# Whole ViT layer (patch embedding, gated attention, top-1 expert FFN) as one hand-synchronised five-engine kernel

A Trainium2 kernel in raw Bass, reviewed for correctness before it was run.

## The reference

~~~python
import numpy as np
import jax
import jax.numpy as jnp
def _softmax(x, axis=-1):
    return jax.nn.softmax(x, axis=axis)
def _gelu(x):
    return jax.nn.gelu(x, approximate=True)
def _silu(x):
    return jax.nn.silu(x)
def _sigmoid(x):
    return jax.nn.sigmoid(x)
def _layernorm(x, axis=-1, eps=1e-05):
    m = jnp.mean(x, axis=axis, keepdims=True)
    v = jnp.var(x, axis=axis, keepdims=True)
    return (x - m) / jnp.sqrt(v + eps)
def _scatter_add(tgt, idx, src, axis=0):
    return tgt.at[idx].add(src)
def _segment_sum(src, seg, n):
    return jax.ops.segment_sum(src, seg, n)
kernel_name = 'mk_vit_tower_postln_d1_tok_img1024_r4_de017f'
def setup_inputs(seed: int=0):
    np.random.seed(seed)
    _w = jnp.asarray
    def _rec_inputs():
        import jax
        import jax.numpy as jnp
        _rk = jax.random.key(seed)
        x = -0.000222058 + 0.999998 * jax.random.normal(jax.random.fold_in(_rk, 1), (32, 3, 64, 64), jnp.float32)
        return x
    x = _rec_inputs()
    def _L0_tok_setup():
        import jax, jax.numpy as jnp
        import numpy as np
        IMG, PS, C, OUT = (64, 16, 3, 256)
        NP = IMG // PS
        IN_FEAT = C * PS * PS
        key = jax.random.key(seed)
        k1, k2, k3, k4 = jax.random.split(key, 4)
        x = jax.random.normal(k1, (128, C, IMG, IMG), dtype=jnp.float32)
        W = jax.random.normal(k2, (OUT, IN_FEAT), dtype=jnp.float32) / np.sqrt(IN_FEAT)
        b = jax.random.normal(k3, (OUT,), dtype=jnp.float32) * 0.01
        pos_emb = jax.random.normal(k4, (NP * NP, OUT), dtype=jnp.float32)
        return {'x': x, 'W': W, 'b': b, 'pos_emb': pos_emb}
    _L0_tok_all = _L0_tok_setup()
    _L0_tok_in = {k: v for k, v in _L0_tok_all.items() if k in ('W', 'b', 'pos_emb')}
    del _L0_tok_all
    def _L0_attn_setup():
        import jax, jax.numpy as jnp
        import numpy as np
        B, T, H = (32, 128, 256)
        L = 128
        E = 512
        S = 128
        SQRT_S = float(np.sqrt(S))
        EPS = 1e-05
        def _rope(x):
            half = x.shape[-1] // 2
            pos = jnp.arange(x.shape[1], dtype=x.dtype)
            inv_freq = 10000.0 ** (jnp.arange(half, dtype=x.dtype) / half)
            sinusoid = pos[:, None] * inv_freq[None, :]
            sin = jnp.sin(sinusoid)[None, :, None, :]
            cos = jnp.cos(sinusoid)[None, :, None, :]
            x1, x2 = jnp.split(x, 2, axis=-1)
            return jnp.concatenate([x1 * cos - x2 * sin, x2 * cos + x1 * sin], axis=-1)
        key = jax.random.key(seed)
        ks = jax.random.split(key, 9)
        return {'x': jax.random.normal(ks[0], (B, T, H), jnp.float32), 'ln_w': jnp.ones((H,), jnp.float32), 'ln_b': jnp.zeros((H,), jnp.float32), 'uv_w': jax.random.normal(ks[1], (2 * E + S, H), jnp.float32) * 0.02, 'uv_b': jnp.zeros((2 * E + S,), jnp.float32), 'gamma': jax.random.uniform(ks[2], (2, S), jnp.float32), 'beta': jax.random.uniform(ks[3], (2, S), jnp.float32), 'w': jax.random.uniform(ks[4], (2 * L - 1,), jnp.float32), 'o_w': jax.random.normal(ks[5], (H, E), jnp.float32) * 0.02, 'o_b': jnp.zeros((H,), jnp.float32)}
    _L0_attn_all = _L0_attn_setup()
    _L0_attn_in = {k: v for k, v in _L0_attn_all.items() if k in ('ln_w', 'ln_b', 'uv_w', 'uv_b', 'gamma', 'beta', 'w', 'o_w', 'o_b')}
    del _L0_attn_all
    def _L0_ffn_setup():
        import jax, jax.numpy as jnp
        import numpy as np
        B, S, H, E, DFF = (4, 1024, 256, 8, 1024)
        key = jax.random.key(seed)
        k0, k1, k2, k3 = jax.random.split(key, 4)
        hidden_states = jax.random.normal(k0, (B, S, H), dtype=jnp.float32)
        gate_w = jax.random.normal(k1, (E, H), dtype=jnp.float32) * 0.02
        w1 = jax.random.normal(k2, (E, H, DFF), dtype=jnp.float32) * 0.02
        b1 = jnp.zeros((E, DFF), dtype=jnp.float32)
        w2 = jax.random.normal(k3, (E, DFF, H), dtype=jnp.float32) * 0.02
        b2 = jnp.zeros((E, H), dtype=jnp.float32)
        return {'hidden_states': hidden_states, 'gate_w': gate_w, 'w1': w1, 'b1': b1, 'w2': w2, 'b2': b2}
    _L0_ffn_all = _L0_ffn_setup()
    _L0_ffn_in = {k: v for k, v in _L0_ffn_all.items() if k in ('gate_w', 'w1', 'b1', 'w2', 'b2')}
    del _L0_ffn_all
    return {'x': x, 'L0_tok_W': _L0_tok_in['W'], 'L0_tok_b': _L0_tok_in['b'], 'L0_tok_pos_emb': _L0_tok_in['pos_emb'], 'L0_attn_ln_w': _L0_attn_in['ln_w'], 'L0_attn_ln_b': _L0_attn_in['ln_b'], 'L0_attn_uv_w': _L0_attn_in['uv_w'], 'L0_attn_uv_b': _L0_attn_in['uv_b'], 'L0_attn_gamma': _L0_attn_in['gamma'], 'L0_attn_beta': _L0_attn_in['beta'], 'L0_attn_w': _L0_attn_in['w'], 'L0_attn_o_w': _L0_attn_in['o_w'], 'L0_attn_o_b': _L0_attn_in['o_b'], 'L0_ffn_gate_w': _L0_ffn_in['gate_w'], 'L0_ffn_w1': _L0_ffn_in['w1'], 'L0_ffn_b1': _L0_ffn_in['b1'], 'L0_ffn_w2': _L0_ffn_in['w2'], 'L0_ffn_b2': _L0_ffn_in['b2']}
def reference(x, L0_tok_W, L0_tok_b, L0_tok_pos_emb, L0_attn_ln_w, L0_attn_ln_b, L0_attn_uv_w, L0_attn_uv_b, L0_attn_gamma, L0_attn_beta, L0_attn_w, L0_attn_o_w, L0_attn_o_b, L0_ffn_gate_w, L0_ffn_w1, L0_ffn_b1, L0_ffn_w2, L0_ffn_b2):
    import jax
    import jax.numpy as jnp
    def _L0_tok_ref(x, W, b, pos_emb):
        import jax, jax.numpy as jnp
        import numpy as np
        IMG, PS, C, OUT = (64, 16, 3, 256)
        NP = IMG // PS
        IN_FEAT = C * PS * PS
        B = x.shape[0]
        p = x.reshape(B, C, NP, PS, NP, PS).transpose(0, 1, 2, 4, 3, 5)
        p = p.transpose(0, 2, 3, 1, 4, 5)
        p = p.reshape(B, NP * NP, IN_FEAT)
        out = jnp.einsum('bnf,of->bno', p, W) + b + pos_emb
        return out
    def _L0_attn_ref(x, ln_w, ln_b, uv_w, uv_b, gamma, beta, w, o_w, o_b):
        import jax, jax.numpy as jnp
        import numpy as np
        B, T, H = (32, 128, 256)
        L = 128
        E = 512
        S = 128
        SQRT_S = float(np.sqrt(S))
        EPS = 1e-05
        def _rope(x):
            half = x.shape[-1] // 2
            pos = jnp.arange(x.shape[1], dtype=x.dtype)
            inv_freq = 10000.0 ** (jnp.arange(half, dtype=x.dtype) / half)
            sinusoid = pos[:, None] * inv_freq[None, :]
            sin = jnp.sin(sinusoid)[None, :, None, :]
            cos = jnp.cos(sinusoid)[None, :, None, :]
            x1, x2 = jnp.split(x, 2, axis=-1)
            return jnp.concatenate([x1 * cos - x2 * sin, x2 * cos + x1 * sin], axis=-1)
        Tq = x.shape[1]
        shortcut = x
        mu = jnp.mean(x, axis=-1, keepdims=True)
        var = jnp.mean(jnp.square(x - mu), axis=-1, keepdims=True)
        xn = (x - mu) / jnp.sqrt(var + EPS) * ln_w + ln_b
        uv = jax.nn.silu(xn @ uv_w.T + uv_b)
        u, v, base = (uv[..., :E], uv[..., E:2 * E], uv[..., 2 * E:])
        base = base[:, :, None, :] * gamma[None, None] + beta
        base = _rope(base)
        q, k = (base[:, :, 0, :], base[:, :, 1, :])
        qk = jnp.einsum('bis,bjs->bij', q, k)
        rel = jnp.arange(Tq)[None, :] - jnp.arange(Tq)[:, None] + (L - 1)
        bias = w[rel]
        kernel = jnp.square(jax.nn.relu(qk / SQRT_S + bias[None]))
        out = u * jnp.einsum('bij,bje->bie', kernel, v)
        return out @ o_w.T + o_b + shortcut
    def _L0_ffn_ref(hidden_states, gate_w, w1, b1, w2, b2):
        import jax, jax.numpy as jnp
        import numpy as np
        B, S, H, E, DFF = (4, 1024, 256, 8, 1024)
        b, s, h = hidden_states.shape
        x = hidden_states.reshape(-1, h)
        gate_logits = x @ gate_w.T
        gate_probs = jax.nn.softmax(gate_logits, axis=-1)
        expert_idx = jnp.argmax(gate_probs, axis=-1)
        expert_w = jnp.take_along_axis(gate_probs, expert_idx[:, None], axis=1)[:, 0]
        out = jnp.zeros_like(x)
        n_experts = w1.shape[0]
        for e in range(n_experts):
            ye = jax.nn.relu(x @ w1[e] + b1[e]) @ w2[e] + b2[e]
            sel = (expert_idx == e)[:, None]
            out = out + jnp.where(sel, ye * expert_w[:, None], 0.0)
        return out.reshape(b, s, h)
    h = _L0_tok_ref(x, L0_tok_W, L0_tok_b, L0_tok_pos_emb)
    h = _layernorm(h + _L0_attn_ref(h, L0_attn_ln_w, L0_attn_ln_b, L0_attn_uv_w, L0_attn_uv_b, L0_attn_gamma, L0_attn_beta, L0_attn_w, L0_attn_o_w, L0_attn_o_b), axis=-1)
    h = _layernorm(h + _L0_ffn_ref(h, L0_ffn_gate_w, L0_ffn_w1, L0_ffn_b1, L0_ffn_w2, L0_ffn_b2), axis=-1)
    return h
_drawn_inputs = setup_inputs
def setup_inputs(seed=0):
    import zlib
    import numpy as np
    out = dict(_drawn_inputs(seed))
    spreads = {'L0_attn_ln_w': (1.0, 0.6),
     'L0_attn_ln_b': (0.0, 0.8),
     'L0_attn_uv_b': (0.0, 0.323),
     'L0_attn_o_b': (0.0, 0.8),
     'L0_ffn_b1': (0.0, 0.8),
     'L0_ffn_b2': (0.0, 0.407)}
    factors = {'L0_tok_b': 7.069, 'L0_attn_gamma': 23.673, 'L0_attn_beta': 8.0, 'L0_attn_w': 53.33}
    for name, (base, spread) in spreads.items():
        noise = np.random.default_rng([zlib.crc32(name.encode()), seed]).standard_normal(out[name].shape)
        drawn = base * np.exp(spread * noise) if base else spread * noise
        out[name] = jnp.asarray(drawn.astype(out[name].dtype))
    for name, factor in factors.items():
        out[name] = (out[name] * factor).astype(out[name].dtype)
    return out
~~~

## The kernel

A first version; none has passed the check yet.

The kernel runs patch embedding, the gated attention unit and the top-1 mixture-of-experts FFN for 512 tokens in one launch, with explicit semaphores between the engines. Expert weights stream into SBUF slots while attention runs, and two of the slots first hold the embedding, UV and output weights. Tokens are sorted by expert with a one-hot matmul and each expert processes a 128-row chunk at its offset. Later experts overwrite the overrun of earlier ones in `sorted_out`, and up to three extra chunks serve crowded experts. An indirect gather then returns the rows to token order for the last layer norm.

~~~python
from contextlib import ExitStack
import numpy as np
import concourse.bass as bass
from concourse import mybir
ALU = mybir.AluOpType
ACT = mybir.ActivationFunctionType
F32 = mybir.dt.float32
BF16 = mybir.dt.bfloat16
I32 = mybir.dt.int32
U32 = mybir.dt.uint32
AX_X = mybir.AxisListType.X
P = 128
IMAGES, TOK, PATCH, CH, SIDE = 32, 16, 16, 3, 4
N = IMAGES * TOK
TILES = N // P
FEAT = CH * PATCH * PATCH
FK = FEAT // P
H = 256
HK = H // P
E_DIM = 512
EK = E_DIM // P
S = 128
UV = 2 * E_DIM + S
EXP = 8
DFF = 1024
DK = DFF // P
BIAS_LEN = 128
EPS = 1e-5
CHUNK = 128
MORE = sum(1 for c in range(1, N) if c * CHUNK + 1 <= N)
MAXC = N // CHUNK - 1
WCOLS = HK * DFF + DK * H
COLS = {}
_at = 0
for _name, _n in (("ln_w", HK), ("ln_b", HK), ("u_b", EK), ("base_b", 1), ("base_b_sw", 1), ("gamma", 2), ("beta", 2),
                  ("gamma_sw", 2), ("beta_sw", 2), ("b1", EXP * DK)):
    COLS[_name] = (_at, _n)
    _at += _n
NCOLS = _at
CONSTS = {}
_at = 0
for _name, _n in (("ident", P), ("block", P), ("cos", TOK), ("sin", TOK), ("rev", EXP), ("thr", EXP * MAXC),
                  ("expert", EXP * MAXC), ("nth", MORE * EXP * MAXC)):
    CONSTS[_name] = (_at, _n)
    _at += _n
NCONSTS = _at
def constant_table():
    t = np.zeros((P, NCONSTS), np.float32)
    def put(name, value):
        a, n = CONSTS[name]
        t[:, a:a + n] = value
    put("ident", np.eye(P))
    i = np.arange(P)
    put("block", i[:, None] // TOK == i[None, :] // TOK)
    half = S // 2
    inv = (10000.0 ** (np.arange(half) / half)).astype(np.float32)
    angle = (np.arange(TOK, dtype=np.float32)[None, :] * inv[:, None]).astype(np.float32)
    put("cos", np.concatenate([np.cos(angle), np.cos(angle)]))
    put("sin", np.concatenate([-np.sin(angle), np.sin(angle)]))
    put("rev", (EXP - np.arange(EXP))[None, :])
    put("thr", np.tile(CHUNK * (1 + np.arange(MAXC)), EXP)[None, :])
    put("expert", np.repeat(np.arange(EXP), MAXC)[None, :])
    put("nth", np.repeat(1 + np.arange(MORE), EXP * MAXC)[None, :])
    return t
def build(nc, xT, wT, uvT, owT, gateT, expw, cols_d, rows_d, pos_d, biasT_d, b2_d, const_d, out):
    ctx = ExitStack()
    with ctx:
        def sb(name, shape, dt=F32):
            return ctx.enter_context(nc.sbuf_tensor(name, shape, dt))
        def sem(name):
            return ctx.enter_context(nc.semaphore(name))
        bank = [ctx.enter_context(nc.psum_tensor(f"bank{i}", [P, 512], F32)) for i in range(8)]
        sorted_out = nc.dram_tensor("sorted_out", [N + CHUNK, H], F32, kind="Internal")
        slots = sb("slots", [P, EXP, WCOLS])
        w_emb = slots[:, 6, 0:FK * H].rearrange("p (k n) -> p k n", k=FK)
        w_uv = slots[:, 6, FK * H:FK * H + HK * UV].rearrange("p (k n) -> p k n", k=HK)
        x_in = slots[:, 7, 0:FK * N].rearrange("p (k n) -> p k n", k=FK)
        w_o = slots[:, 7, FK * N:FK * N + EK * H].rearrange("p (k n) -> p k n", k=EK)
        def w1(slot):
            return slots[:, slot, 0:HK * DFF].rearrange("p (k n) -> p k n", k=HK)
        def w2(slot):
            return slots[:, slot, HK * DFF:WCOLS].rearrange("p (k n) -> p k n", k=DK)
        cols = sb("cols", [P, NCOLS])
        rows = sb("rows", [P, 2 * H + E_DIM])
        tok_b, o_b, v_b = rows[:, 0:H], rows[:, H:2 * H], rows[:, 2 * H:]
        pos = sb("pos", [P, H])
        rel_bias = sb("rel_bias", [P, P])
        gate = sb("gate", [P, HK, EXP])
        const = sb("const", [P, NCONSTS])
        def col(name, i=0, n=1):
            return cols[:, COLS[name][0] + i:COLS[name][0] + i + n]
        def con(name, rows_=P):
            a, n = CONSTS[name]
            return const[0:rows_, a:a + n]
        ident = con("ident")
        iota = sb("iota", [P, N])
        upper = sb("upper", [P, P], BF16)
        ones = sb("ones", [P, P], BF16)
        minus_half = sb("minus_half", [P, 1])
        h = sb("h", [P, TILES, H])
        z = sb("z", [P, TILES, H])
        xn = sb("xn", [P, TILES, H])
        xnT = sb("xnT", [P, HK, N])
        uT = sb("uT", [P, EK, N])
        v = sb("v", [P, TILES, E_DIM])
        rotary = sb("rotary", [P, 6, N])
        base = rotary[:, 0:2, :]
        qk = rotary[:, 2:4, :]
        qk_sw = rotary[:, 4:6, :]
        b2 = rotary[:, 0:4, :].rearrange("p a n -> p (a n)").rearrange("p (e h) -> p e h", e=EXP)
        yc = rotary[:, 4, :].rearrange("p (b h) -> p b h", b=2)
        att = sb("att", [P, TILES, P])
        h2 = sb("h2", [P, TILES, H])
        h2T = sb("h2T", [P, TILES, HK, P])
        xs = sb("xs", [P, HK, N + CHUNK])
        xc = sb("xc", [P, 2, HK, CHUNK])
        by_token = xn
        result = xnT[:, :, :].rearrange("p k n -> p (k n)").rearrange("p (t h) -> p t h", t=TILES)
        onehot = uT
        hid = v[:, :, :].rearrange("p t e -> p (t e)").rearrange("p (b k c) -> p b k c", b=2, k=DK)
        b1_more = sb("b1_more", [P, MORE, DK])
        b2_more = sb("b2_more", [P, MORE, H])
        stats = sb("stats", [P, 3, TILES, 6])
        mv = sb("mv", [P, 3, TILES, 2])
        vare = sb("vare", [P, 3, TILES])
        rstd = sb("rstd", [P, 3, TILES])
        logit = sb("logit", [P, TILES, EXP])
        top = sb("top", [P, TILES])
        ntop = sb("ntop", [P, TILES])
        expl = sb("expl", [P, TILES, EXP])
        expsum = sb("expsum", [P, TILES])
        weight = sb("weight", [P, TILES])
        cand = sb("cand", [P, TILES, EXP])
        first = sb("first", [P, TILES])
        chosen = sb("chosen", [P, TILES, EXP])
        chosen_b = sb("chosen_b", [P, TILES * EXP], BF16)
        cnt = sb("cnt", [P, EXP, TILES])
        incl = sb("incl", [P, EXP, TILES])
        excl = sb("excl", [P, EXP, TILES])
        zero32 = sb("zero32", [P, EXP * TILES])
        rank = sb("rank", [P, TILES, EXP])
        slot = sb("slot", [P, TILES])
        slot_u = sb("slot_u", [P, TILES], U32)
        total = sb("total", [1, EXP])
        over = sb("over", [1, EXP, MAXC])
        place = sb("place", [1, EXP * MAXC])
        from_a = sb("from_a", [1, EXP, MAXC])
        end = sb("end", [1, EXP])
        pick = sb("pick", [1, 2, MORE, EXP * MAXC])
        pick2 = sb("pick2", [1, 2, MORE, EXP * MAXC])
        meta_f = sb("meta_f", [1, 16])
        meta = sb("meta", [1, 16], I32)
        M_MORE, M_EXPERT, M_FROM = EXP, EXP + 1, EXP + 1 + MORE
        in_x = [sem(f"in_x{k}") for k in range(FK)]
        in_const = sem("in_const")
        in_cols = sem("in_cols")
        in_rows = sem("in_rows")
        in_uv = sem("in_uv")
        in_ow = sem("in_ow")
        in_gate = sem("in_gate")
        in_b2 = sem("in_b2")
        in_w = [sem(f"in_w{e}") for e in range(EXP)]
        made_const = sem("made_const")
        posb_ready = sem("posb_ready")
        emb_done = sem("emb_done")
        h_ready = sem("h_ready")
        z0_ready = sem("z0_ready")
        stats_done = sem("stats_done")
        mv_ready = sem("mv_ready")
        vare_ready = sem("vare_ready")
        rstd_ready = sem("rstd_ready")
        xn_ready = sem("xn_ready")
        xnT_done = sem("xnT_done")
        xnT_ready = sem("xnT_ready")
        v_done = sem("v_done")
        vpre_ready = sem("vpre_ready")
        v_ready = sem("v_ready")
        base_done = sem("base_done")
        base_ready = sem("base_ready")
        affine_ready = sem("affine_ready")
        rope_a = sem("rope_a")
        rope_b = sem("rope_b")
        qk_ready = sem("qk_ready")
        u_done = sem("u_done")
        u_ready = sem("u_ready")
        score_done = sem("score_done")
        biased = sem("biased")
        clipped = sem("clipped")
        att_ready = sem("att_ready")
        av_done = sem("av_done")
        gated = sem("gated")
        o_done = sem("o_done")
        z_ready = sem("z_ready")
        h2_ready = sem("h2_ready")
        h2T_done = sem("h2T_done")
        h2T_ready = sem("h2T_ready")
        logit_done = sem("logit_done")
        route = sem("route")
        ntop_ready = sem("ntop_ready")
        exp_ready = sem("exp_ready")
        chosen_ready = sem("chosen_ready")
        rank_done = sem("rank_done")
        slot_ready = sem("slot_ready")
        onehot_ready = sem("onehot_ready")
        meta_ready = sem("meta_ready")
        sort_done = sem("sort_done")
        xs_ready = sem("xs_ready")
        xc_ready = sem("xc_ready")
        hid_done = sem("hid_done")
        hid_ready_a = sem("hid_ready_a")
        hid_ready_d = sem("hid_ready_d")
        b_more = sem("b_more")
        yc_done = sem("yc_done")
        yc_ready = sem("yc_ready")
        stored = sem("stored")
        fetched = [sem(f"fetched{t}") for t in range(TILES)]
        mixed = sem("mixed")
        out_ready = sem("out_ready")
        out_stored = sem("out_stored")
        block = ctx.enter_context(nc.Block())
        def tile(t):
            return slice(t * P, (t + 1) * P)
        def emb_bank(t):
            return bank[(0, 1, 6, 7)[t]][:, 0:H]
        def xnT_bank(t):
            return bank[2 + t // 2][:, (t % 2) * H:(t % 2 + 1) * H].rearrange("p (k n) -> p k n", k=HK)
        def v_bank(t):
            return bank[4 + t % 2][:, :]
        base_bank = bank[6]
        def u_bank(m):
            return bank[(7, 0, 1, 2)[m]][:, :]
        def score_bank(t):
            return bank[3][:, tile(t)]
        def av_bank(t):
            return bank[4 + t % 2][:, :]
        def o_bank(t):
            return bank[(6, 6, 0, 0)[t]][:, (t % 2) * H:(t % 2 + 1) * H]
        def h2T_bank(t):
            return bank[(7, 7, 1, 1)[t]][:, (t % 2) * H:(t % 2 + 1) * H].rearrange("p (k n) -> p k n", k=HK)
        logit_bank = bank[2][:, 0:TILES * EXP]
        rank_bank = bank[2][:, 64:64 + TILES * EXP]
        cnt_bank = bank[2][:, 128:128 + TILES * EXP]
        def sort_bank(m):
            return bank[3 + m][:, :]
        def hid_bank(n, half):
            return bank[(5, 6, 7, 0)[2 * (n % 2) + half]]
        def yc_bank(n):
            return bank[1 + n % 2][:, 0:H]
        @block.sync
        def _(sp):
            for k in range(FK):
                sp.dma_start(x_in[:, k, :], xT[:, k, :]).then_inc(in_x[k], 16)
            sp.dma_start(w_uv, uvT).then_inc(in_uv, 16)
            sp.dma_start(w_o, owT).then_inc(in_ow, 16)
            for e in range(6):
                sp.dma_start(slots[:, e, :], expw[e]).then_inc(in_w[e], 16)
            sp.wait_ge(u_done, EK)
            sp.dma_start(slots[:, 6, :], expw[6]).then_inc(in_w[6], 16)
            sp.wait_ge(score_done, TILES)
            sp.dma_start(rotary[:, 0:4, :].rearrange("p a n -> p (a n)"), b2_d.partition_broadcast(P)).then_inc(in_b2, 16)
            sp.wait_ge(o_done, TILES)
            sp.dma_start(slots[:, 7, :], expw[7]).then_inc(in_w[7], 16)
            sp.wait_ge(meta_ready, 1)
            more = sp.value_load(meta[0:1, M_MORE:M_MORE + 1], min_val=0, max_val=MORE)
            for m in range(MORE):
                with sp.If(more > m):
                    e = sp.value_load(meta[0:1, M_EXPERT + m:M_EXPERT + m + 1], min_val=0, max_val=EXP - 1)
                    sp.wait_ge(yc_done, m + 1)
                    sp.dma_start(slots[:, m, :], expw[bass.ds(e, 1)].rearrange("a p n -> (a p) n"))\
                        .then_inc(in_w[m], 16)
            for n in range(EXP):
                start = sp.value_load(meta[0:1, n:n + 1], min_val=0, max_val=N)
                sp.wait_ge(yc_ready, n + 1)
                if n:
                    sp.wait_ge(stored, 16 * n)
                sp.dma_start(sorted_out[bass.ds(start, CHUNK), :], yc[:, n % 2, :]).then_inc(stored, 16)
            for m in range(MORE):
                n = EXP + m
                with sp.If(more > m):
                    start = sp.value_load(meta[0:1, M_FROM + m:M_FROM + m + 1], min_val=0, max_val=N)
                    sp.wait_ge(yc_ready, n + 1)
                    sp.wait_ge(stored, 16 * n)
                    sp.dma_start(sorted_out[bass.ds(start, CHUNK), :], yc[:, n % 2, :]).then_inc(stored, 16)
            for t in range(TILES):
                sp.wait_ge(out_ready, t + 1)
                sp.dma_start(out[tile(t), :], result[:, t, :]).then_inc(out_stored, 16)
            sp.wait_ge(out_stored, 16 * TILES)
        @block.gpsimd
        def _(pool):
            pool.memset(ones[:, :], 1.0).then_inc(made_const, 1)
            pool.memset(minus_half[:, :], -0.5).then_inc(made_const, 1)
            pool.memset(zero32[:, :], 0.0).then_inc(made_const, 1)
            pool.memset(xs[:, :, N:], 0.0).then_inc(made_const, 1)
            pool.wait_ge(made_const, 4)
            pool.affine_select(out=upper[:, :], in_=ones[:, :], compare_op=ALU.is_gt, fill=0.0, base=0,
                               pattern=[[1, P]], channel_multiplier=-1).then_inc(made_const, 1)
            pool.iota(iota[:, :], [[1, N]], base=0, channel_multiplier=0,
                      allow_small_or_imprecise_dtypes=True).then_inc(made_const, 1)
            pool.wait_ge(in_rows, 48)
            pool.tensor_tensor(pos[:, :], pos[:, :], tok_b, ALU.add).then_inc(posb_ready, 1)
            def rsqrt(ln, t):
                i = TILES * ln + t
                pool.wait_ge(mv_ready, i + 1)
                pool.tensor_scalar(vare[:, ln, t:t + 1], mv[:, ln, t, 1:2], EPS, None, ALU.add).then_inc(vare_ready, 1)
                pool.wait_ge(vare_ready, i + 1)
                pool.tensor_tensor(rstd[:, ln, t:t + 1], vare[:, ln, t:t + 1], minus_half[:, :], ALU.pow)\
                    .then_inc(rstd_ready, 1)
            for t in range(TILES):
                rsqrt(0, t)
            for t in range(TILES):
                pool.wait_ge(h_ready, t + 1)
                pool.tensor_tensor(z[:, t, :], h[:, t, :], h[:, t, :], ALU.add).then_inc(z0_ready, 1)
                pool.wait_ge(z0_ready, 2 * t + 1)
                pool.tensor_tensor(z[:, t, :], z[:, t, :], o_b, ALU.add).then_inc(z0_ready, 1)
            for t in range(TILES):
                rsqrt(1, t)
            pool.wait_ge(meta_ready, 1)
            more = pool.value_load(meta[0:1, M_MORE:M_MORE + 1], min_val=0, max_val=MORE)
            pool.wait_ge(stored, 16 * EXP)
            for m in range(MORE):
                with pool.If(more > m):
                    pool.wait_ge(stored, 16 * (EXP + m + 1))
            for t in range(TILES):
                pool.indirect_dma_start(by_token[:, t, :], None, sorted_out[:, :],
                                        bass.IndirectOffsetOnAxis(ap=slot_u[:, t:t + 1], axis=0))\
                    .then_inc(fetched[t], 16)
            for t in range(TILES):
                rsqrt(2, t)
        @block.scalar
        def _(act):
            for k in range(FK):
                act.dma_start(w_emb[:, k, :], wT[:, k, :]).then_inc(in_x[k], 16)
            act.dma_start(const[:, :], const_d).then_inc(in_const, 16)
            act.dma_start(cols[:, :], cols_d).then_inc(in_cols, 16)
            act.dma_start(rows[:, :], rows_d.partition_broadcast(P)).then_inc(in_rows, 16)
            act.dma_start(pos[:, :], pos_d).then_inc(in_rows, 16)
            act.dma_start(rel_bias[:, :], biasT_d).then_inc(in_rows, 16)
            act.dma_start(gate[:, :, :], gateT).then_inc(in_gate, 16)
            act.wait_ge(in_cols, 16)
            def xnT_copy(t):
                act.wait_ge(xnT_done, t + 1)
                for m in range(HK):
                    act.activation(xnT[:, m, tile(t)], xnT_bank(t)[:, m, :], ACT.Identity,
                                   scale=col("ln_w", m), bias=col("ln_b", m)).then_inc(xnT_ready, 1)
            def v_silu(t):
                act.wait_ge(vpre_ready, t + 1)
                act.activation(v[:, t, :], v[:, t, :], ACT.Silu).then_inc(v_ready, 1)
            for t in range(TILES):
                xnT_copy(t)
                if t >= 2:
                    v_silu(t - 2)
            v_silu(2)
            act.wait_ge(base_done, 1)
            act.activation(base[:, 0, :], base_bank[:, :], ACT.Silu, bias=col("base_b")).then_inc(base_ready, 1)
            for a, b in ((0, S // 2), (S // 2, 0)):
                act.activation(base[b:b + S // 2, 1, :], base_bank[a:a + S // 2, :], ACT.Silu,
                               bias=cols[a:a + S // 2, COLS["base_b"][0]:COLS["base_b"][0] + 1]).then_inc(base_ready, 1)
            v_silu(3)
            act.wait_ge(base_ready, 3)
            for j in range(2):
                act.activation(qk[:, j, :], base[:, 0, :], ACT.Identity, scale=col("gamma", j), bias=col("beta", j))\
                    .then_inc(affine_ready, 1)
                act.activation(qk_sw[:, j, :], base[:, 1, :], ACT.Identity, scale=col("gamma_sw", j),
                               bias=col("beta_sw", j)).then_inc(affine_ready, 1)
            for m in range(EK):
                act.wait_ge(u_done, m + 1)
                act.activation(uT[:, m, :], u_bank(m), ACT.Silu, bias=col("u_b", m)).then_inc(u_ready, 1)
            for t in range(TILES):
                act.wait_ge(h2T_done, t + 1)
                act.activation(h2T[:, t, :, :], h2T_bank(t), ACT.Copy).then_inc(h2T_ready, 1)
            for t in range(TILES):
                act.wait_ge(ntop_ready, 1)
                act.activation(expl[:, t, :], logit[:, t, :], ACT.Exp, bias=ntop[:, t:t + 1],
                               accum_out=expsum[:, t:t + 1]).then_inc(exp_ready, 1)
            act.wait_ge(sort_done, 1)
            act.activation(xs[:, 0, 0:N], sort_bank(0), ACT.Copy).then_inc(xs_ready, 1)
            def hidden(n, b1_col):
                act.wait_ge(hid_done, 2 * n + 1)
                if n >= 2:
                    act.wait_ge(yc_done, n - 1)
                for c in range(DK // 2):
                    act.activation(hid[:, n % 2, c, :], hid_bank(n, 0)[:, c * CHUNK:(c + 1) * CHUNK], ACT.Relu,
                                   bias=b1_col(c)).then_inc(hid_ready_a, 1)
            for n in range(EXP):
                hidden(n, lambda c, n=n: col("b1", n * DK + c))
            act.wait_ge(meta_ready, 1)
            more = act.value_load(meta[0:1, M_MORE:M_MORE + 1], min_val=0, max_val=MORE)
            for m in range(MORE):
                with act.If(more > m):
                    act.wait_ge(xc_ready, EXP + m + 1)
                    hidden(EXP + m, lambda c, m=m: b1_more[:, m, c:c + 1])
        @block.tensor
        def _(pe):
            for k in range(FK):
                pe.wait_ge(in_x[k], 32)
                for t in range(TILES):
                    mm = pe.matmul(emb_bank(t), x_in[:, k, tile(t)], w_emb[:, k, :], start=(k == 0), stop=(k == FK - 1))
                    if k == FK - 1:
                        mm.then_inc(emb_done, 1)
            pe.wait_ge(in_const, 16)
            def turn_xn(t):
                pe.wait_ge(xn_ready, t + 1)
                for m in range(HK):
                    tr = pe.transpose(xnT_bank(t)[:, m, :], xn[:, t, tile(m)], ident)
                tr.then_inc(xnT_done, 1)
            def v_product(t):
                pe.wait_ge(xnT_ready, HK * (t + 1))
                if t >= 2:
                    pe.wait_ge(vpre_ready, t - 1)
                for k in range(HK):
                    mm = pe.matmul(v_bank(t), xnT[:, k, tile(t)], w_uv[:, k, E_DIM:2 * E_DIM], start=(k == 0),
                                   stop=(k == HK - 1))
                mm.then_inc(v_done, 1)
            turn_xn(0)
            turn_xn(1)
            pe.wait_ge(in_uv, 16)
            v_product(0)
            turn_xn(2)
            v_product(1)
            turn_xn(3)
            v_product(2)
            v_product(3)
            for k in range(HK):
                mm = pe.matmul(base_bank[:, :], w_uv[:, k, 2 * E_DIM:UV], xnT[:, k, :], start=(k == 0),
                               stop=(k == HK - 1))
            mm.then_inc(base_done, 1)
            for m in range(EK):
                for k in range(HK):
                    mm = pe.matmul(u_bank(m), w_uv[:, k, m * P:(m + 1) * P], xnT[:, k, :], start=(k == 0),
                                   stop=(k == HK - 1))
                mm.then_inc(u_done, 1)
            pe.wait_ge(qk_ready, 2)
            for t in range(TILES):
                pe.matmul(score_bank(t), qk[:, 1, tile(t)], qk[:, 0, tile(t)], start=True, stop=True)\
                    .then_inc(score_done, 1)
            def attend(t):
                pe.wait_ge(att_ready, t + 1)
                pe.wait_ge(v_ready, TILES)
                if t >= 2:
                    pe.wait_ge(gated, t - 1)
                for m in range(EK):
                    mm = pe.matmul(av_bank(t)[:, tile(m)], v[:, t, tile(m)], att[:, t, :], start=True, stop=True)
                mm.then_inc(av_done, 1)
            def project(t):
                pe.wait_ge(gated, t + 1)
                pe.wait_ge(in_ow, 16)
                for m in range(EK):
                    mm = pe.matmul(o_bank(t), uT[:, m, tile(t)], w_o[:, m, :], start=(m == 0), stop=(m == EK - 1))
                mm.then_inc(o_done, 1)
            def turn_h2(t):
                pe.wait_ge(h2_ready, t + 1)
                for m in range(HK):
                    tr = pe.transpose(h2T_bank(t)[:, m, :], h2[:, t, tile(m)], ident)
                tr.then_inc(h2T_done, 1)
            def logits(t):
                pe.wait_ge(h2T_ready, t + 1)
                pe.wait_ge(in_gate, 16)
                for m in range(HK):
                    mm = pe.matmul(logit_bank[:, t * EXP:(t + 1) * EXP], h2T[:, t, m, :], gate[:, m, :],
                                   start=(m == 0), stop=(m == HK - 1))
                mm.then_inc(logit_done, 1)
            attend(0)
            attend(1)
            project(0)
            attend(2)
            project(1)
            attend(3)
            project(2)
            turn_h2(0)
            project(3)
            turn_h2(1)
            logits(0)
            turn_h2(2)
            logits(1)
            turn_h2(3)
            logits(2)
            logits(3)
            pe.wait_ge(chosen_ready, 1)
            pe.wait_ge(made_const, 6)
            pe.matmul(rank_bank, upper[:, :], chosen_b[:, :], start=True, stop=True)
            pe.matmul(cnt_bank, ones[:, :], chosen_b[:, :], start=True, stop=True).then_inc(rank_done, 1)
            for m in range(HK):
                for t in range(TILES):
                    if m == 0:
                        pe.wait_ge(onehot_ready, t + 1)
                    mm = pe.matmul(sort_bank(m), h2[:, t, tile(m)], onehot[:, t, :], start=(t == 0),
                                   stop=(t == TILES - 1))
                mm.then_inc(sort_done, 1)
            def hidden(n, slot_):
                pe.wait_ge(xc_ready, n + 1)
                if n >= 2:
                    pe.wait_ge(hid_ready_a, DK // 2 * (n - 1))
                    pe.wait_ge(hid_ready_d, DK // 2 * (n - 1))
                for c in range(DK):
                    for k in range(HK):
                        mm = pe.matmul(hid_bank(n, c // 4)[:, (c % 4) * CHUNK:(c % 4 + 1) * CHUNK],
                                       w1(slot_)[:, k, c * P:(c + 1) * P], xc[:, n % 2, k, :], start=(k == 0),
                                       stop=(k == HK - 1))
                    if c % 4 == 3:
                        mm.then_inc(hid_done, 1)
            def output(n, slot_):
                if n >= 2:
                    pe.wait_ge(yc_ready, n - 1)
                for c in range(DK):
                    if c % 4 == 0:
                        pe.wait_ge(hid_ready_d if c else hid_ready_a, DK // 2 * (n + 1))
                    mm = pe.matmul(yc_bank(n), hid[:, n % 2, c, :], w2(slot_)[:, c, :], start=(c == 0),
                                   stop=(c == DK - 1))
                mm.then_inc(yc_done, 1)
            for n in range(EXP):
                pe.wait_ge(in_w[n], 16)
                hidden(n, n)
                if n:
                    output(n - 1, n - 1)
            output(EXP - 1, EXP - 1)
            more = pe.value_load(meta[0:1, M_MORE:M_MORE + 1], min_val=0, max_val=MORE)
            for m in range(MORE):
                with pe.If(more > m):
                    pe.wait_ge(in_w[m], 32)
                    hidden(EXP + m, m)
                    output(EXP + m, m)
        @block.vector
        def _(dve):
            def moments(ln, t, src):
                i = TILES * ln + t
                dve.bn_stats(stats[:, ln, t, :], src).then_inc(stats_done, 1)
                dve.wait_ge(stats_done, i + 1)
                dve.bn_aggr(mv[:, ln, t, :], stats[:, ln, t, :]).then_inc(mv_ready, 1)
            def normalise(ln, t, dst, src, done):
                dve.wait_ge(mv_ready, TILES * ln + t + 1)
                dve.wait_ge(rstd_ready, TILES * ln + t + 1)
                dve.tensor_scalar(dst, src, mv[:, ln, t, 0:1], rstd[:, ln, t:t + 1], ALU.subtract, ALU.mult)\
                    .then_inc(done, 1)
            dve.wait_ge(posb_ready, 1)
            for t in range(TILES + 1):
                if t < TILES:
                    dve.wait_ge(emb_done, t + 1)
                    dve.tensor_tensor(h[:, t, :], emb_bank(t), pos[:, :], ALU.add).then_inc(h_ready, 1)
                    dve.wait_ge(h_ready, t + 1)
                    moments(0, t, h[:, t, :])
                if t:
                    normalise(0, t - 1, xn[:, t - 1, :], h[:, t - 1, :], xn_ready)
            for t in range(TILES):
                dve.wait_ge(v_done, t + 1)
                dve.tensor_tensor(v[:, t, :], v_bank(t), v_b, ALU.add).then_inc(vpre_ready, 1)
            def over_images(name):
                return con(name).unsqueeze(1).to_broadcast([P, IMAGES, TOK])
            def by_image(ap):
                return ap.rearrange("p (i t) -> p i t", i=IMAGES)
            dve.wait_ge(in_const, 16)
            for j in range(2):
                dve.wait_ge(affine_ready, 2 * j + 1)
                dve.tensor_tensor(by_image(qk[:, j, :]), by_image(qk[:, j, :]), over_images("cos"), ALU.mult)\
                    .then_inc(rope_a, 1)
                dve.wait_ge(affine_ready, 2 * j + 2)
                dve.tensor_tensor(by_image(qk_sw[:, j, :]), by_image(qk_sw[:, j, :]), over_images("sin"), ALU.mult)\
                    .then_inc(rope_b, 1)
                dve.wait_ge(rope_a, j + 1)
                dve.wait_ge(rope_b, j + 1)
                dve.tensor_tensor(qk[:, j, :], qk[:, j, :], qk_sw[:, j, :], ALU.add).then_inc(qk_ready, 1)
            for t in range(TILES):
                dve.wait_ge(score_done, t + 1)
                dve.scalar_tensor_tensor(out=att[:, t, :], in0=score_bank(t), scalar=1.0 / float(np.sqrt(S)),
                                         in1=rel_bias[:, :], op0=ALU.mult, op1=ALU.add).then_inc(biased, 1)
                dve.wait_ge(biased, t + 1)
                dve.scalar_tensor_tensor(out=att[:, t, :], in0=att[:, t, :], scalar=0.0, in1=con("block"),
                                         op0=ALU.max, op1=ALU.mult).then_inc(clipped, 1)
                dve.wait_ge(clipped, t + 1)
                dve.tensor_tensor(att[:, t, :], att[:, t, :], att[:, t, :], ALU.mult).then_inc(att_ready, 1)
            def gate_u(t):
                dve.wait_ge(av_done, t + 1)
                dve.wait_ge(u_ready, EK)
                dve.tensor_tensor(uT[:, :, tile(t)], uT[:, :, tile(t)],
                                  av_bank(t).rearrange("p (m n) -> p m n", m=EK), ALU.mult).then_inc(gated, 1)
            def residual(t):
                dve.wait_ge(o_done, t + 1)
                dve.wait_ge(z0_ready, 2 * (t + 1))
                dve.tensor_tensor(z[:, t, :], z[:, t, :], o_bank(t), ALU.add).then_inc(z_ready, 1)
                dve.wait_ge(z_ready, t + 1)
                moments(1, t, z[:, t, :])
            gate_u(0)
            gate_u(1)
            residual(0)
            gate_u(2)
            normalise(1, 0, h2[:, 0, :], z[:, 0, :], h2_ready)
            residual(1)
            gate_u(3)
            normalise(1, 1, h2[:, 1, :], z[:, 1, :], h2_ready)
            residual(2)
            normalise(1, 2, h2[:, 2, :], z[:, 2, :], h2_ready)
            residual(3)
            normalise(1, 3, h2[:, 3, :], z[:, 3, :], h2_ready)
            step = [0]
            def then(ins):
                step[0] += 1
                ins.then_inc(route, 1)
                dve.wait_ge(route, step[0])
            def per_tile(ap):
                return ap.unsqueeze(2).to_broadcast([P, TILES, EXP])
            dve.wait_ge(logit_done, TILES)
            then(dve.tensor_copy(logit[:, :, :], logit_bank.rearrange("p (t e) -> p t e", t=TILES)))
            then(dve.tensor_reduce(top[:, :], logit[:, :, :], AX_X, ALU.max))
            then(dve.tensor_tensor(cand[:, :, :], logit[:, :, :], per_tile(top[:, :]), ALU.is_equal))
            rev = con("rev").unsqueeze(1).to_broadcast([P, TILES, EXP])
            then(dve.tensor_tensor(cand[:, :, :], cand[:, :, :], rev, ALU.mult))
            then(dve.tensor_reduce(first[:, :], cand[:, :, :], AX_X, ALU.max))
            then(dve.tensor_tensor(chosen[:, :, :], rev, per_tile(first[:, :]), ALU.is_equal))
            dve.tensor_copy(chosen_b[:, :].rearrange("p (t e) -> p t e", t=TILES), chosen[:, :, :])\
                .then_inc(chosen_ready, 1)
            dve.tensor_scalar(ntop[:, :], top[:, :], -1.0, None, ALU.mult).then_inc(ntop_ready, 1)
            dve.wait_ge(rank_done, 1)
            dve.wait_ge(made_const, 4)
            then(dve.tensor_copy(cnt[:, :, :], cnt_bank.rearrange("p (t e) -> p e t", t=TILES)))
            cnt_row = cnt[:, :, :].rearrange("p e t -> p (e t)")
            incl_row = incl[:, :, :].rearrange("p e t -> p (e t)")
            then(dve.tensor_tensor_scan(incl_row, cnt_row, zero32[:, :], 0.0, ALU.add, ALU.add))
            then(dve.tensor_tensor(excl[:, :, :], incl[:, :, :], cnt[:, :, :], ALU.subtract))
            then(dve.tensor_tensor(rank[:, :, :], rank_bank.rearrange("p (t e) -> p t e", t=TILES),
                                   excl[:, :, :].rearrange("p e t -> p t e"), ALU.add))
            then(dve.tensor_tensor(rank[:, :, :], rank[:, :, :], chosen[:, :, :], ALU.mult))
            then(dve.tensor_reduce(slot[:, :], rank[:, :, :], AX_X, ALU.add))
            dve.wait_ge(gated, TILES)
            dve.wait_ge(o_done, TILES)
            for t in range(TILES):
                dve.tensor_scalar(onehot[:, t, :], iota[:, :], slot[:, t:t + 1], None, ALU.is_equal)\
                    .then_inc(onehot_ready, 1)
            dve.tensor_copy(slot_u[:, :], slot[:, :]).then_inc(slot_ready, 1)
            by_expert = [1, EXP, MAXC]
            def spread(ap):
                return ap.unsqueeze(2).to_broadcast(by_expert)
            offs = excl[0:1, :, 0]
            thr = con("thr", 1).rearrange("p (e c) -> p e c", e=EXP)
            then(dve.tensor_tensor(end[:, :], incl[0:1, :, TILES - 1], incl[0:1, :, TILES - 1], ALU.max))
            then(dve.tensor_tensor(total[:, :], end[:, :], offs, ALU.subtract))
            then(dve.tensor_tensor(over[:, :, :], spread(total[:, :]), thr, ALU.is_gt))
            over_row = over[:, :, :].rearrange("p e c -> p (e c)")
            then(dve.tensor_tensor_scan(place[:, :], over_row, zero32[0:1, 0:EXP * MAXC], 0.0, ALU.add, ALU.add))
            then(dve.tensor_copy(meta_f[:, M_MORE:M_MORE + 1], place[:, EXP * MAXC - 1:EXP * MAXC]))
            then(dve.tensor_tensor(place[:, :], place[:, :], over_row, ALU.mult))
            then(dve.tensor_tensor(from_a[:, :, :], spread(offs), thr, ALU.add))
            then(dve.tensor_scalar(end[:, :], end[:, :], float(-CHUNK), None, ALU.add))
            then(dve.tensor_tensor(from_a[:, :, :], from_a[:, :, :], spread(end[:, :]), ALU.min))
            nth = con("nth", 1).rearrange("p (m i) -> p m i", m=MORE)
            def for_each(ap):
                return ap.unsqueeze(1).to_broadcast([1, MORE, EXP * MAXC])
            then(dve.tensor_tensor(pick[:, 0, :, :], for_each(place[:, :]), nth, ALU.is_equal))
            then(dve.tensor_tensor(pick2[:, 0, :, :], pick[:, 0, :, :], for_each(con("expert", 1)), ALU.mult))
            then(dve.tensor_tensor(pick2[:, 1, :, :], pick[:, 0, :, :],
                                   for_each(from_a[:, :, :].rearrange("p e c -> p (e c)")), ALU.mult))
            then(dve.tensor_reduce(meta_f[:, M_EXPERT:M_EXPERT + 2 * MORE],
                                   pick2[:, :, :, :].rearrange("p a m i -> p (a m) i"), AX_X, ALU.add))
            then(dve.tensor_copy(meta_f[:, 0:EXP], offs))
            dve.tensor_copy(meta[:, 0:EXP + 1 + 2 * MORE], meta_f[:, 0:EXP + 1 + 2 * MORE]).then_inc(meta_ready, 1)
            dve.wait_ge(exp_ready, TILES)
            then(dve.reciprocal(weight[:, :], expsum[:, :]))
            dve.wait_ge(sort_done, 2)
            dve.tensor_copy(xs[:, 1, 0:N], sort_bank(1)).then_inc(xs_ready, 1)
            dve.wait_ge(xs_ready, 2)
            dve.wait_ge(meta_ready, 1)
            def fetch_chunk(n, at):
                start = dve.value_load(meta[0:1, at:at + 1], min_val=0, max_val=N)
                if n >= 2:
                    dve.wait_ge(hid_done, 2 * (n - 1))
                dve.tensor_copy(xc[:, n % 2, :, :], xs[:, :, bass.ds(start, CHUNK)]).then_inc(xc_ready, 1)
            def hidden(n, b1_col):
                dve.wait_ge(hid_done, 2 * n + 2)
                if n >= 2:
                    dve.wait_ge(yc_done, n - 1)
                for c in range(DK // 2, DK):
                    dve.tensor_scalar(hid[:, n % 2, c, :], hid_bank(n, 1)[:, (c - 4) * CHUNK:(c - 3) * CHUNK],
                                      b1_col(c), 0.0, ALU.add, ALU.max).then_inc(hid_ready_d, 1)
            def output(n, b2_row):
                dve.wait_ge(yc_done, n + 1)
                if n >= 2:
                    dve.wait_ge(stored, 16 * (n - 1))
                dve.tensor_tensor(yc[:, n % 2, :], yc_bank(n), b2_row, ALU.add).then_inc(yc_ready, 1)
            dve.wait_ge(in_b2, 16)
            dve.wait_ge(in_cols, 16)
            fetch_chunk(0, 0)
            fetch_chunk(1, 1)
            for n in range(EXP):
                hidden(n, lambda c, n=n: col("b1", n * DK + c))
                if n + 2 < EXP:
                    fetch_chunk(n + 2, n + 2)
                if n:
                    output(n - 1, b2[:, n - 1, :])
            output(EXP - 1, b2[:, EXP - 1, :])
            more = dve.value_load(meta[0:1, M_MORE:M_MORE + 1], min_val=0, max_val=MORE)
            for m in range(MORE):
                n = EXP + m
                with dve.If(more > m):
                    e = dve.value_load(meta[0:1, M_EXPERT + m:M_EXPERT + m + 1], min_val=0, max_val=EXP - 1)
                    b1_all = col("b1", 0, EXP * DK).rearrange("p (e c) -> p e c", e=EXP)
                    dve.tensor_copy(b1_more[:, m:m + 1, :], b1_all[:, bass.ds(e, 1), :]).then_inc(b_more, 1)
                    dve.tensor_copy(b2_more[:, m:m + 1, :], b2[:, bass.ds(e, 1), :]).then_inc(b_more, 1)
                    dve.wait_ge(b_more, 2 * m + 2)
                    fetch_chunk(n, M_FROM + m)
                    hidden(n, lambda c, m=m: b1_more[:, m, c:c + 1])
                    output(n, b2_more[:, m, :])
            for t in range(TILES + 1):
                if t < TILES:
                    dve.wait_ge(fetched[t], 16)
                    dve.scalar_tensor_tensor(out=by_token[:, t, :], in0=by_token[:, t, :], scalar=weight[:, t:t + 1],
                                             in1=h2[:, t, :], op0=ALU.mult, op1=ALU.add).then_inc(mixed, 1)
                    dve.wait_ge(mixed, t + 1)
                    moments(2, t, by_token[:, t, :])
                if t:
                    normalise(2, t - 1, result[:, t - 1, :], by_token[:, t - 1, :], out_ready)
def kernel(x, L0_tok_W, L0_tok_b, L0_tok_pos_emb, L0_attn_ln_w, L0_attn_ln_b, L0_attn_uv_w, L0_attn_uv_b,
           L0_attn_gamma, L0_attn_beta, L0_attn_w, L0_attn_o_w, L0_attn_o_b, L0_ffn_gate_w, L0_ffn_w1, L0_ffn_b1,
           L0_ffn_w2, L0_ffn_b2):
    import concourse.bacc as bacc
    from concourse.bass_utils import run_bass_kernel_spmd
    def chunks(a):
        a = np.asarray(a)
        return np.ascontiguousarray(a.reshape(a.shape[0] // P, P, a.shape[1]).transpose(1, 0, 2))
    def column(a):
        return np.asarray(a).reshape(-1, P).T
    def swap(a):
        return np.concatenate([a[S // 2:], a[:S // 2]])
    patches = np.asarray(x).reshape(IMAGES, CH, SIDE, PATCH, SIDE, PATCH).transpose(0, 2, 4, 1, 3, 5).reshape(N, FEAT)
    uv_b = np.asarray(L0_attn_uv_b)
    gamma, beta = np.asarray(L0_attn_gamma).T, np.asarray(L0_attn_beta).T
    base_b = uv_b[2 * E_DIM:].reshape(S, 1)
    cols = {"ln_w": column(L0_attn_ln_w), "ln_b": column(L0_attn_ln_b), "u_b": column(uv_b[:E_DIM]),
            "base_b": base_b, "base_b_sw": swap(base_b), "gamma": gamma, "beta": beta, "gamma_sw": swap(gamma),
            "beta_sw": swap(beta), "b1": column(np.asarray(L0_ffn_b1).reshape(-1))}
    local = np.arange(P) % TOK
    w1 = np.asarray(L0_ffn_w1).reshape(EXP, HK, P, DFF).transpose(0, 2, 1, 3).reshape(EXP, P, HK * DFF)
    w2 = np.asarray(L0_ffn_w2).reshape(EXP, DK, P, H).transpose(0, 2, 1, 3).reshape(EXP, P, DK * H)
    arrays = {
        "patchesT": chunks(patches.T),
        "embed_wT": chunks(np.asarray(L0_tok_W).T),
        "uv_wT": chunks(np.asarray(L0_attn_uv_w).T),
        "o_wT": chunks(np.asarray(L0_attn_o_w).T),
        "gate_wT": chunks(np.asarray(L0_ffn_gate_w).T),
        "expert_w": np.concatenate([w1, w2], axis=2),
        "param_cols": np.concatenate([cols[name] for name in COLS], axis=1),
        "param_rows": np.concatenate([np.asarray(L0_tok_b), np.asarray(L0_attn_o_b), uv_b[E_DIM:2 * E_DIM]]),
        "pos_emb": np.tile(np.asarray(L0_tok_pos_emb), (P // TOK, 1)),
        "rel_bias": np.asarray(L0_attn_w)[local[:, None] - local[None, :] + BIAS_LEN - 1],
        "expert_b2": np.asarray(L0_ffn_b2).reshape(-1),
        "consts": constant_table(),
    }
    nc = bacc.Bacc("TRN2", target_bir_lowering=False, num_devices=1)
    arrays = {k: np.ascontiguousarray(a) for k, a in arrays.items()}
    ins = [nc.dram_tensor(f"{k}_d", a.shape, mybir.dt.from_np(a.dtype), kind="ExternalInput").ap() for k, a in arrays.items()]
    out = nc.dram_tensor("out", [N, H], F32, kind="ExternalOutput").ap()
    build(nc, *ins, out)
    r = run_bass_kernel_spmd(nc, [{f"{k}_d": a for k, a in arrays.items()}], core_ids=[0])
    return r.results[0]["out"].reshape(IMAGES, TOK, H)
~~~

## The check

The check is the build for the chip, then a run in the instruction-level simulator with its race detector on. The run must end, and the outputs must be finite and agree with the reference within bounds. The ways it can end:

A. it passes
B. a data race: two accesses to the same memory (SBUF, PSUM or DRAM) that nothing orders, a PSUM bank conflict among them
C. a semaphore race: a wait that different increments can meet, or an increment or clear that is not ordered with a wait and can change what the wait sees
D. deadlock or hang: instructions wait on each other for ever, whether the build finds the cycle, the simulator stops, or the run times out
E. NaN or inf turns up in an output or on the way
F. wrong values: finite, but they differ from the reference by more than the check allows
G. a read of memory that was never written or still holds another tile's data, or an access out of bounds
H. the build refuses the kernel: no space, an operand or instruction that the hardware rules do not allow, or a check of the builder such as low-precision accumulation
I. the chip stops the program with an error

## The review, before the run

**PSUM banks (highest risk).** All eight 2 KiB banks are allocated, and several stages put independent tiles side by side in one bank.

- Scores: `score_bank(t)` is `bank[3][:, tile(t)]`. PE issues four matmuls back to back, each with `.then_inc(score_done, 1)`.
- DVE needs only `dve.wait_ge(score_done, t + 1)` before it reads its 128 columns. With `score_done` = 1, DVE reads columns 0–127 of bank 3 while PE still writes columns 128–511 on the same partitions.
- The bytes are disjoint, but the bank and the quadrants are the same and no wait separates them. The PSUM page of the Trainium skill counts this as a collision and says to guard by bank × quadrant, not by address.
- `xnT_bank` has the same form: ACT copies tile 0 from bank 2 while `turn_xn(1)` waits only for `xn_ready`.
- `o_bank` in bank 6: `residual(0)` reads the first half, and `project(1)` waits only for `gated` ≥ 2, which is raised before that read.
- `h2T_bank` in bank 7: `turn_h2(1)` does not wait for `h2T_ready`.

Byte-level ordering holds in all four places. Bank-level ordering holds in none. The scores overlap most surely, since three fp32 matmuls are still queued when DVE starts.

**Other bank reuse: safe.**
- Embedding uses four separate banks, so its interleaved accumulation groups do not clear each other's bits.
- `v_bank` and `av_bank` reuse waits on `vpre_ready` and `gated`.
- `hid_bank` gives ACT and DVE separate banks and waits for 4(n−1) on both ready semaphores. `yc_bank` alternates and waits for `yc_ready` ≥ n−1.
- Logits are read only after `logit_done` = 4, and rank and counts only after both matmuls.

**SBUF aliases: safe.**
- Slot 6 is reloaded after `u_done` = 4 and slot 7 after `o_done` = 4.
- `b2` lands over `base` and `qk` after `score_done` = 4.
- `onehot` over `uT` waits for `gated` and `o_done`. `hid` over `v` follows PE order through `hid_done`.
- `xc` reuse waits for `hid_done` ≥ 2(n−1). `yc` reuse waits for `stored` ≥ 16(n−1).

**Semaphores: safe.** `in_x` waits for 32, `in_rows` for 48, and `xs_ready` for the full 2. `stored` has one DMA in flight at a time. The second increment of `in_w[m]` comes after `yc_done` ≥ m+1, so after PE's first wait. `slot_ready` has no waiter, but `meta_ready` comes later in DVE order and covers `slot_u`. `iota` reaches DVE through PE's `made_const` ≥ 6 and `rank_done`.

**Deadlock: none found.** With three extra chunks SP waits for `yc_done` = 3 before its first store. PE can reach `output(2)` without any store, because DVE first needs `stored` in its own `output(2)`.

**Indices and routing: safe.** MORE = 3 is the true maximum for 512 tokens. Extra starts are `min(offs + 128c, end − 128)`, so they stay within their expert. A start of 512 fits the 640-row `sorted_out` and the 640-column `xs`, whose tail is zeroed. Every gathered slot is written. Ties go to the first expert.

**Layouts: safe.** The bias is transposed to match k·q scores, the swapped rotary halves carry the signed sine, and the residual 2h + o_b matches the reference.

**Space.** Allocations sum to about 206 KiB per partition against roughly 208 KiB usable on the skill's SBUF page. It is tight but fits.

**Numerics.** The rotary angles reach about 130,000 radians, so a one-ulp difference in `inv` shifts a phase by up to about 0.01. That is a small exposure. Builder acceptance of `ALU.pow` on GpSimd and of the positional reduce arguments is unproven here.

**Least trusted place:** bank 3 during the scores, where PE writes and DVE reads are unordered.

A 0.35, B 0.44, C 0.02, D 0.03, E 0.01, F 0.05, G 0.02, H 0.07, I 0.01

Forecast: B.

## The result

The version failed with a data race.

~~~text
PsumBankConflict: PSUM bank conflict (core 0): PE WRITE(bank2) and the earlier Activation READ(bank2) both use PSUM bank 2, partitions 0-31, and nothing orders them: the earlier instruction is Activation instruction #14 and engine PE is only synchronized with Activation instructions through #0. Two engines may not access one 2048-byte PSUM bank within the same 32-partition quadrant at the same time, reads included and whether or not their bytes overlap (here partitions 0-127 on Activation and 0-127 on PE): the bank is one single-ported RAM per partition and the hardware does not arbitrate. On trn2 the NEFF runs to completion and NRT reports TRAINIUM_NC_ERROR_TYPE_PSUM_COLLISION (NRT_EXEC_COMPLETED_WITH_ERR, code 1004), a colliding read can return corrupted data and a colliding Activation or DVE write is mostly dropped; measured for every pairing of a PE write, an Activation read or write and a DVE read or write in one block, clean across quadrants and across banks. Order the two with a semaphore wait, or put them on different banks. (neuron-cc's scheduler fences such pairs, in a pass concourse does not run; Tile serializes the accesses to each PSUM bank.)
Prior Instruction I-465 : ACT Activation out=[dt.float32@xnT_set+512:[[1024, 128], [1, 128]]] in=[dt.float32@bank2_set+128:[[512, 128], [1, 128]], dt.float32@cols_set+3:[[82, 128], [1, 1]], dt.float32@cols_set+1:[[82, 128], [1, 1]], 0] func=ActivationFunctionType.Identity  update:S[xnT_ready]++1
Current Instruction I-643 :  PE Matmult wait:S[xn_ready]>=2 out=[dt.float32@bank2_set+256:[[512, 128], [1, 128]]] in=[dt.float32@const_set:[[416, 128], [1, 128]], dt.float32@xn_set+256:[[1024, 128], [1, 128]]] start_tensor_calc=True stop_tensor_calc=True is_transpose=True tile_size=(128, 128) tile_position=(0, 0) 
~~~

## The repair

A later version passed the same check. Against the failing version:

~~~diff
--- before.py
+++ after.py
@@ -223,29 +223,29 @@
         def emb_bank(t):
             return bank[(0, 1, 6, 7)[t]][:, 0:H]
         def xnT_bank(t):
-            return bank[2 + t // 2][:, (t % 2) * H:(t % 2 + 1) * H].rearrange("p (k n) -> p k n", k=HK)
+            return bank[2 + t % 2][:, 0:H].rearrange("p (k n) -> p k n", k=HK)
         def v_bank(t):
             return bank[4 + t % 2][:, :]
         base_bank = bank[6]
         def u_bank(m):
             return bank[(7, 0, 1, 2)[m]][:, :]
         def score_bank(t):
-            return bank[3][:, tile(t)]
+            return bank[(3, 3, 6, 6)[t]][:, (t % 2) * P:(t % 2 + 1) * P]
         def av_bank(t):
             return bank[4 + t % 2][:, :]
         def o_bank(t):
-            return bank[(6, 6, 0, 0)[t]][:, (t % 2) * H:(t % 2 + 1) * H]
+            return bank[(0, 1, 7, 2)[t]][:, 0:H]
         def h2T_bank(t):
-            return bank[(7, 7, 1, 1)[t]][:, (t % 2) * H:(t % 2 + 1) * H].rearrange("p (k n) -> p k n", k=HK)
-        logit_bank = bank[2][:, 0:TILES * EXP]
-        rank_bank = bank[2][:, 64:64 + TILES * EXP]
-        cnt_bank = bank[2][:, 128:128 + TILES * EXP]
+            return bank[(3, 6, 0, 1)[t]][:, 0:H].rearrange("p (k n) -> p k n", k=HK)
+        logit_bank = bank[4][:, 0:TILES * EXP]
+        rank_bank = bank[4][:, 64:64 + TILES * EXP]
+        cnt_bank = bank[4][:, 128:128 + TILES * EXP]
         def sort_bank(m):
-            return bank[3 + m][:, :]
+            return bank[5 + m][:, :]
         def hid_bank(n, half):
-            return bank[(5, 6, 7, 0)[2 * (n % 2) + half]]
+            return bank[(7, 0, 1, 2)[2 * (n % 2) + half]]
         def yc_bank(n):
-            return bank[1 + n % 2][:, 0:H]
+            return bank[3 + n % 2][:, 0:H]
         @block.sync
         def _(sp):
             for k in range(FK):
@@ -400,6 +400,8 @@
             pe.wait_ge(in_const, 16)
             def turn_xn(t):
                 pe.wait_ge(xn_ready, t + 1)
+                if t >= 2:
+                    pe.wait_ge(xnT_ready, HK * (t - 1))
                 for m in range(HK):
                     tr = pe.transpose(xnT_bank(t)[:, m, :], xn[:, t, tile(m)], ident)
                 tr.then_inc(xnT_done, 1)
@@ -559,7 +561,7 @@
                 dve.wait_ge(rope_b, j + 1)
                 dve.tensor_tensor(qk[:, j, :], qk[:, j, :], qk_sw[:, j, :], ALU.add).then_inc(qk_ready, 1)
             for t in range(TILES):
-                dve.wait_ge(score_done, t + 1)
+                dve.wait_ge(score_done, 2 * (t // 2) + 2)
                 dve.scalar_tensor_tensor(out=att[:, t, :], in0=score_bank(t), scalar=1.0 / float(np.sqrt(S)),
                                          in1=rel_bias[:, :], op0=ALU.mult, op1=ALU.add).then_inc(biased, 1)
                 dve.wait_ge(biased, t + 1)
~~~

## Which parts matter

Each of these was run through the same check:

- the repair without its part at lines 403 to 403 (from `for m in range(HK):`) of the failing version: passed the check
- only the part of the repair at lines 226 to 226 (from `return bank[2 + t // 2][:, (t % 2) * H:(t % 2 + 1) * H].rearrange("p (`) of the failing version: failed with a data race ("PsumBankConflict: PSUM bank conflict (core 0): DVE READ(bank3) and the earlier PE WRITE(bank3) both use PSUM bank 3, partitions 0-31, and nothing orders them: the earlier instruction is PE instruction #54 and engine DVE is only synchronized with PE instructions through #51. Two engines may not access one 2048-byte PSUM bank within the same 32-partition quadrant at the same time, reads included and whether or not their bytes overlap (here partitions 0-127 on PE and 0-127 on DVE): the bank is one single-ported RAM per partition and the hardware does not ar")
- the repair without its part at lines 233 to 233 (from `return bank[3][:, tile(t)]`) of the failing version: failed with a data race ("PsumBankConflict: PSUM bank conflict (core 0): DVE READ(bank3) and the earlier PE WRITE(bank3) both use PSUM bank 3, partitions 0-31, and nothing orders them: the earlier instruction is PE instruction #54 and engine DVE is only synchronized with PE instructions through #52. Two engines may not access one 2048-byte PSUM bank within the same 32-partition quadrant at the same time, reads included and whether or not their bytes overlap (here partitions 0-127 on PE and 0-127 on DVE): the bank is one single-ported RAM per partition and the hardware does not ar")
- the repair without its part at lines 237 to 248 (from `return bank[(6, 6, 0, 0)[t]][:, (t % 2) * H:(t % 2 + 1) * H]`) of the failing version: failed with a data race ("PsumBankConflict: PSUM bank conflict (core 0): DVE READ(bank6) and the earlier PE WRITE(bank6) both use PSUM bank 6, partitions 0-31, and nothing orders them: the earlier instruction is PE instruction #74 and engine DVE is only synchronized with PE instructions through #66. Two engines may not access one 2048-byte PSUM bank within the same 32-partition quadrant at the same time, reads included and whether or not their bytes overlap (here partitions 0-127 on PE and 0-127 on DVE): the bank is one single-ported RAM per partition and the hardware does not ar")
- the repair without its part at lines 562 to 562 (from `dve.wait_ge(score_done, t + 1)`) of the failing version: failed with a data race ("PsumBankConflict: PSUM bank conflict (core 0): DVE READ(bank3) and the earlier PE WRITE(bank3) both use PSUM bank 3, partitions 0-31, and nothing orders them: the earlier instruction is PE instruction #52 and engine DVE is only synchronized with PE instructions through #51. Two engines may not access one 2048-byte PSUM bank within the same 32-partition quadrant at the same time, reads included and whether or not their bytes overlap (here partitions 0-127 on PE and 0-127 on DVE): the bank is one single-ported RAM per partition and the hardware does not ar")
- only the part of the repair at lines 233 to 233 (from `return bank[3][:, tile(t)]`) of the failing version: failed with a data race, as before

## Why

**The fault.** Several stages put the results of consecutive tiles side by side in one PSUM bank. The handshakes then order the bytes of each tile but not the bank. The pair the tool names is in the first such stage, the transposes of `xn`:

`return bank[2 + t // 2][:, (t % 2) * H:(t % 2 + 1) * H]`

Tiles 0 and 1 both have `2 + t // 2` = 2, in columns 0–255 and 256–511.

- The earlier instruction is an Activation read at `bank2_set+128` into `xnT_set+512`. That is `xnT_copy(0)` with m = 1. ACT issues 6 + 6 DMAs first, so the two copies of tile 0 are its 13th and 14th instructions, which agrees with "#14".
- The later instruction is a PE transpose at `bank2_set+256` with `wait:S[xn_ready]>=2`. That is the first transpose of `turn_xn(1)`.

`xn_ready` is raised by DVE. PE's first wait on ACT's copies is in `v_product(0)`, which comes after `turn_xn(1)`. Nothing therefore keeps the write off the bank while ACT reads it.

**What removes it.** `return bank[2 + t % 2][:, 0:H]` puts tiles 0 and 1 in banks 2 and 3. Run alone, it gets past bank 2 and the check stops at bank 3, so the kernel held more than one such fault.

The wait added in `turn_xn`, `pe.wait_ge(xnT_ready, HK * (t - 1))`, is not needed: the repair without it passed. `v_product(0)` already waits for `xnT_ready` ≥ 2 before `turn_xn(2)`, and `v_product(1)` waits for 4 before `turn_xn(3)`.

**The scores.** PE issues 24 embedding matmuls, 8 transposes, 8 for v, 2 for base and 8 for u, 50 in all, so the scores are #51 to #54. All four were in bank 3, and DVE began after `score_done` = 1, which is #51. The repair has two halves, and both are needed:

- Pairs go to banks 3 and 6. Without this, DVE is synchronised through #52 and meets #54.
- DVE waits for `2 * (t // 2) + 2`, that is for both writers of the bank. Without this, it is synchronised through #51 and meets #52.

**Projection and later banks.** Attention and projection continue the count: `attend(0)` and `attend(1)` take #55–62, `project(0)` #63–66, `attend(2)` #67–70, `project(1)` #71–74. Without the part at lines 237 to 248, the tool reports a DVE read of bank 6 synchronised through #66 against the write #74. That is `residual(0)` against `project(1)`. The new `o_bank` gives each tile its own bank.

That part also moves h2T, logits, rank, counts, sort, hid and yc, and it was left out only as a whole. By the code, the old `h2T_bank` had the fault too: `turn_h2(1)` waits for `h2_ready`, not for ACT's copy out of bank 7 (not run by itself). Logits had to leave bank 2 once `o_bank(3)` took it, because `logits(0)` does not wait for `residual(3)`; this is also read from the code, not run. Whether rank, counts, sort, hid and yc had to move is not settled.

The needed lines are a cure. They either separate the engines by bank or, for the scores, make the reader wait for both score matmuls in its bank.

## On a chip

Yes, it can do harm: the Trainium skill's PSUM page reports, measured on trn2, that a TensorE write together with a ScalarE or VectorE read in one bank and quadrant raises PSUM_COLLISION (status 1004), even when the columns are disjoint, and that colliding reads mostly return wrong data. The tool message names the same error and says that a colliding read can return corrupted data. Whether the two instructions would overlap in time on a given run is not shown.

## The review in hindsight

The review forecast B and named the pair that was reported: "ACT copies tile 0 from bank 2 while `turn_xn(1)` waits only for `xn_ready`." The deciding step was to ask, for each bank holding two tiles, whether PE's next write waits for the reader of the other half. It concluded that "Bank-level ordering holds in none."

Of its four places, the runs confirm three: bank 2, bank 3 and bank 6. The fourth, `h2T_bank`, was never isolated.

Two real flaws remain. It gave A 0.35 although it had found four unordered pairs and closed none of them with a line of code. It also named the scores as least trusted and as the surest overlap, since "three fp32 matmuls are still queued when DVE starts". The race there is real, but that ranking argues from likely timing, while the message speaks of instructions that "nothing orders". The transposes come earlier in program order and were reported first.

## What to carry to other kernels

When tiles share a PSUM bank, check order by bank and quadrant, not by column. Before each write, find the wait that covers the other engine's last read of that bank, and before each read, the wait that covers every write issued into it. Reads of one bank and quadrant by two engines need the same check. A per-tile handshake does not by itself order two tiles that share a bank and quadrant: look for a wait of the reader on every write already issued there, as the paired scores now have, or of the next writer on that read. After one such conflict is mended, look for the same layout in later stages, because each failing run here reported one conflict.
